# Token numbering and DRAM row layout for the expert block transfers and the combine loads

A Trainium2 kernel in raw Bass, reviewed for correctness before it was run.

## The reference

~~~python
import numpy as np
import jax
import jax.numpy as jnp
def _softmax(x, axis=-1):
    return jax.nn.softmax(x, axis=axis)
def _gelu(x):
    return jax.nn.gelu(x, approximate=True)
def _silu(x):
    return jax.nn.silu(x)
def _sigmoid(x):
    return jax.nn.sigmoid(x)
def _layernorm(x, axis=-1, eps=1e-05):
    m = jnp.mean(x, axis=axis, keepdims=True)
    v = jnp.var(x, axis=axis, keepdims=True)
    return (x - m) / jnp.sqrt(v + eps)
def _scatter_add(tgt, idx, src, axis=0):
    return tgt.at[idx].add(src)
def _segment_sum(src, seg, n):
    return jax.ops.segment_sum(src, seg, n)
kernel_name = 'mk_hybrid_d1_jaxref_r8_af849f'
def setup_inputs(seed: int=0):
    np.random.seed(seed)
    _w = jnp.asarray
    def _L0_attn_a_setup():
        import jax, jax.numpy as jnp
        import numpy as np
        N_HEADS, D_HEAD, D_EMBED = (16, 64, 128)
        BATCH, SEQ = (8, 128)
        WEIGHT_ALPHA = 1.0
        key = jax.random.key(seed)
        k1, k2, k3, k4, k5 = jax.random.split(key, 5)
        scale = WEIGHT_ALPHA / np.sqrt(D_EMBED)
        x = jax.random.normal(k1, (BATCH, SEQ, D_EMBED), dtype=jnp.float32)
        W_K = scale * jax.random.normal(k2, (N_HEADS, D_HEAD, D_EMBED), dtype=jnp.float32)
        W_Q = scale * jax.random.normal(k3, (N_HEADS, D_HEAD, D_EMBED), dtype=jnp.float32)
        W_V = scale * jax.random.normal(k4, (N_HEADS, D_HEAD, D_EMBED), dtype=jnp.float32)
        W_O = scale * jax.random.normal(k5, (D_EMBED, N_HEADS * D_HEAD), dtype=jnp.float32)
        return {'x': x, 'W_K': W_K, 'W_Q': W_Q, 'W_V': W_V, 'W_O': W_O}
    _L0_attn_a_in = _L0_attn_a_setup()
    def _L0_attn_b_setup():
        import jax, jax.numpy as jnp
        import numpy as np
        B, T, D = (2, 512, 128)
        H, DK, DV = (8, 128, 128)
        INTER = 512
        CHUNK = 128
        EPS = 1e-05
        def rmsnorm(x, w, eps=EPS):
            return x * jax.lax.rsqrt(jnp.mean(x * x, axis=-1, keepdims=True) + eps) * w
        def linear_attention(x, Wq, Wk, Wv, Wo, out_norm_w):
            b, t, d = x.shape
            n = t // CHUNK
            q = (x @ Wq).reshape(b, t, H, DK).transpose(0, 2, 1, 3)
            k = (x @ Wk).reshape(b, t, H, DK).transpose(0, 2, 1, 3)
            v = (x @ Wv).reshape(b, t, H, DV).transpose(0, 2, 1, 3)
            qc = q.reshape(b, H, n, CHUNK, DK).transpose(2, 0, 1, 3, 4)
            kc = k.reshape(b, H, n, CHUNK, DK).transpose(2, 0, 1, 3, 4)
            vc = v.reshape(b, H, n, CHUNK, DV).transpose(2, 0, 1, 3, 4)
            causal = jnp.tril(jnp.ones((CHUNK, CHUNK), dtype=bool))
            def step(S, qkv):
                qb, kb, vb = qkv
                attn = jnp.einsum('bhid,bhjd->bhij', qb, kb)
                attn = jnp.where(causal, attn, 0.0)
                o = jnp.einsum('bhij,bhjv->bhiv', attn, vb) + jnp.einsum('bhid,bhdv->bhiv', qb, S)
                S = S + jnp.einsum('bhid,bhiv->bhdv', kb, vb)
                return (S, o)
            S0 = jnp.zeros((b, H, DK, DV), x.dtype)
            _, o = jax.lax.scan(step, S0, (qc, kc, vc))
            o = o.transpose(1, 2, 0, 3, 4).reshape(b, H, t, DV)
            o = rmsnorm(o, out_norm_w)
            o = o.transpose(0, 2, 1, 3).reshape(b, t, H * DV)
            return o @ Wo
        key = jax.random.key(seed)
        ks = jax.random.split(key, 9)
        s = 0.02
        return {'hidden_states': jax.random.normal(ks[0], (B, T, D), jnp.float32), 'attn_norm_w': jnp.ones((D,), jnp.float32), 'Wq': jax.random.normal(ks[1], (D, H * DK), jnp.float32) * s, 'Wk': jax.random.normal(ks[2], (D, H * DK), jnp.float32) * s, 'Wv': jax.random.normal(ks[3], (D, H * DV), jnp.float32) * s, 'Wo': jax.random.normal(ks[4], (H * DV, D), jnp.float32) * s, 'attn_out_norm_w': jnp.ones((DV,), jnp.float32), 'mlp_norm_w': jnp.ones((D,), jnp.float32), 'Wgate': jax.random.normal(ks[5], (D, INTER), jnp.float32) * s, 'Wup': jax.random.normal(ks[6], (D, INTER), jnp.float32) * s, 'Wdown': jax.random.normal(ks[7], (INTER, D), jnp.float32) * s}
    _L0_attn_b_in = _L0_attn_b_setup()
    def _L0_ffn_setup():
        import jax, jax.numpy as jnp
        import numpy as np
        B, S, H, F, E, K = (4, 512, 128, 512, 8, 2)
        LN_EPS = 1e-05
        key = jax.random.key(seed)
        kx, kr, k1, k2 = jax.random.split(key, 4)
        x = jax.random.normal(kx, (B, S, H), dtype=jnp.float32)
        gamma = jnp.ones((H,), jnp.float32)
        beta = jnp.zeros((H,), jnp.float32)
        Wr = jax.random.normal(kr, (H, E), jnp.float32) * 0.02
        br = jnp.zeros((E,), jnp.float32)
        W1 = jax.random.normal(k1, (E, H, F), jnp.float32) * (1.0 / np.sqrt(H))
        b1 = jnp.zeros((E, F), jnp.float32)
        W2 = jax.random.normal(k2, (E, F, H), jnp.float32) * (1.0 / np.sqrt(F))
        b2 = jnp.zeros((E, H), jnp.float32)
        return {'x': x, 'gamma': gamma, 'beta': beta, 'Wr': Wr, 'br': br, 'W1': W1, 'b1': b1, 'W2': W2, 'b2': b2}
    _L0_ffn_in = _L0_ffn_setup()
    _d = {'L0_attn_a_x': _L0_attn_a_in['x'], 'L0_attn_a_W_K': _L0_attn_a_in['W_K'], 'L0_attn_a_W_Q': _L0_attn_a_in['W_Q'], 'L0_attn_a_W_V': _L0_attn_a_in['W_V'], 'L0_attn_a_W_O': _L0_attn_a_in['W_O'], 'L0_attn_b_attn_norm_w': _L0_attn_b_in['attn_norm_w'], 'L0_attn_b_Wq': _L0_attn_b_in['Wq'], 'L0_attn_b_Wk': _L0_attn_b_in['Wk'], 'L0_attn_b_Wv': _L0_attn_b_in['Wv'], 'L0_attn_b_Wo': _L0_attn_b_in['Wo'], 'L0_attn_b_attn_out_norm_w': _L0_attn_b_in['attn_out_norm_w'], 'L0_attn_b_mlp_norm_w': _L0_attn_b_in['mlp_norm_w'], 'L0_attn_b_Wgate': _L0_attn_b_in['Wgate'], 'L0_attn_b_Wup': _L0_attn_b_in['Wup'], 'L0_attn_b_Wdown': _L0_attn_b_in['Wdown'], 'L0_ffn_gamma': _L0_ffn_in['gamma'], 'L0_ffn_beta': _L0_ffn_in['beta'], 'L0_ffn_Wr': _L0_ffn_in['Wr'], 'L0_ffn_br': _L0_ffn_in['br'], 'L0_ffn_W1': _L0_ffn_in['W1'], 'L0_ffn_b1': _L0_ffn_in['b1'], 'L0_ffn_W2': _L0_ffn_in['W2'], 'L0_ffn_b2': _L0_ffn_in['b2']}
    _x0 = _d['L0_attn_a_x']
    _d['L0_attn_a_x'] = jax.random.normal(jax.random.fold_in(jax.random.key(seed), 1), (8, 512, 128), dtype=_x0.dtype)
    del _x0
    return _d
def reference(L0_attn_a_x, L0_attn_a_W_K, L0_attn_a_W_Q, L0_attn_a_W_V, L0_attn_a_W_O, L0_attn_b_attn_norm_w, L0_attn_b_Wq, L0_attn_b_Wk, L0_attn_b_Wv, L0_attn_b_Wo, L0_attn_b_attn_out_norm_w, L0_attn_b_mlp_norm_w, L0_attn_b_Wgate, L0_attn_b_Wup, L0_attn_b_Wdown, L0_ffn_gamma, L0_ffn_beta, L0_ffn_Wr, L0_ffn_br, L0_ffn_W1, L0_ffn_b1, L0_ffn_W2, L0_ffn_b2):
    def _L0_attn_a_ref(x, W_K, W_Q, W_V, W_O):
        import jax, jax.numpy as jnp
        import numpy as np
        N_HEADS, D_HEAD, D_EMBED = (16, 64, 128)
        BATCH, SEQ = (8, 128)
        WEIGHT_ALPHA = 1.0
        b, seq, _ = x.shape
        d_head = W_K.shape[1]
        k = jnp.einsum('ahe,bce->bach', W_K, x)
        q = jnp.einsum('ahe,bce->bach', W_Q, x)
        v = jnp.einsum('ahe,bce->bach', W_V, x)
        scores = jnp.einsum('bach,baCh->bacC', k, q)
        mask = jnp.tril(jnp.ones((seq, seq), dtype=scores.dtype))
        masked = jnp.tril(scores) - 10000000000.0 * (1.0 - mask)
        attn = jax.nn.softmax(masked / np.sqrt(d_head), axis=-1)
        z = jnp.einsum('bach,bacC->baCh', v, attn)
        z_flat = z.transpose(0, 2, 1, 3).reshape(b, seq, -1)
        out = jnp.einsum('ef,bcf->bce', W_O, z_flat)
        return out
    def _L0_attn_b_ref(hidden_states, attn_norm_w, Wq, Wk, Wv, Wo, attn_out_norm_w, mlp_norm_w, Wgate, Wup, Wdown):
        import jax, jax.numpy as jnp
        import numpy as np
        B, T, D = (2, 512, 128)
        H, DK, DV = (8, 128, 128)
        INTER = 512
        CHUNK = 128
        EPS = 1e-05
        def rmsnorm(x, w, eps=EPS):
            return x * jax.lax.rsqrt(jnp.mean(x * x, axis=-1, keepdims=True) + eps) * w
        def linear_attention(x, Wq, Wk, Wv, Wo, out_norm_w):
            b, t, d = x.shape
            n = t // CHUNK
            q = (x @ Wq).reshape(b, t, H, DK).transpose(0, 2, 1, 3)
            k = (x @ Wk).reshape(b, t, H, DK).transpose(0, 2, 1, 3)
            v = (x @ Wv).reshape(b, t, H, DV).transpose(0, 2, 1, 3)
            qc = q.reshape(b, H, n, CHUNK, DK).transpose(2, 0, 1, 3, 4)
            kc = k.reshape(b, H, n, CHUNK, DK).transpose(2, 0, 1, 3, 4)
            vc = v.reshape(b, H, n, CHUNK, DV).transpose(2, 0, 1, 3, 4)
            causal = jnp.tril(jnp.ones((CHUNK, CHUNK), dtype=bool))
            def step(S, qkv):
                qb, kb, vb = qkv
                attn = jnp.einsum('bhid,bhjd->bhij', qb, kb)
                attn = jnp.where(causal, attn, 0.0)
                o = jnp.einsum('bhij,bhjv->bhiv', attn, vb) + jnp.einsum('bhid,bhdv->bhiv', qb, S)
                S = S + jnp.einsum('bhid,bhiv->bhdv', kb, vb)
                return (S, o)
            S0 = jnp.zeros((b, H, DK, DV), x.dtype)
            _, o = jax.lax.scan(step, S0, (qc, kc, vc))
            o = o.transpose(1, 2, 0, 3, 4).reshape(b, H, t, DV)
            o = rmsnorm(o, out_norm_w)
            o = o.transpose(0, 2, 1, 3).reshape(b, t, H * DV)
            return o @ Wo
        x = hidden_states
        h = rmsnorm(x, attn_norm_w)
        x = x + linear_attention(h, Wq, Wk, Wv, Wo, attn_out_norm_w)
        h = rmsnorm(x, mlp_norm_w)
        x = x + jax.nn.silu(h @ Wgate) * (h @ Wup) @ Wdown
        return x
    def _L0_ffn_ref(x, gamma, beta, Wr, br, W1, b1, W2, b2):
        import jax, jax.numpy as jnp
        import numpy as np
        B, S, H, F, E, K = (4, 512, 128, 512, 8, 2)
        LN_EPS = 1e-05
        residual = x
        mu = jnp.mean(x, axis=-1, keepdims=True)
        var = jnp.var(x, axis=-1, keepdims=True)
        xn = (x - mu) * jax.lax.rsqrt(var + LN_EPS) * gamma + beta
        probs = jax.nn.softmax(xn @ Wr + br, axis=-1)
        scores, idx = jax.lax.top_k(probs, K)
        def expert_fn(w):
            W1_e, b1_e, W2_e, b2_e = w
            return jax.nn.relu(xn @ W1_e + b1_e) @ W2_e + b2_e
        full = jax.lax.map(expert_fn, (W1, b1, W2, b2))
        full = jnp.moveaxis(full, 0, 2)
        c = jnp.einsum('ef,efh->eh', jax.nn.relu(b1), W2) + b2
        c_total = c.sum(axis=0)
        sel_full = jnp.take_along_axis(full, idx[..., None], axis=2)
        c_sel = c[idx]
        output = jnp.sum(scores[..., None] * (sel_full - c_sel + c_total), axis=2)
        return residual + output
    x = L0_attn_a_x
    x = x + _L0_attn_a_ref(_layernorm(x, axis=-1), L0_attn_a_W_K, L0_attn_a_W_Q, L0_attn_a_W_V, L0_attn_a_W_O)
    x = x + _L0_ffn_ref(_layernorm(x, axis=-1), L0_ffn_gamma, L0_ffn_beta, L0_ffn_Wr, L0_ffn_br, L0_ffn_W1, L0_ffn_b1, L0_ffn_W2, L0_ffn_b2)
    x = x + _L0_attn_b_ref(_layernorm(x, axis=-1), L0_attn_b_attn_norm_w, L0_attn_b_Wq, L0_attn_b_Wk, L0_attn_b_Wv, L0_attn_b_Wo, L0_attn_b_attn_out_norm_w, L0_attn_b_mlp_norm_w, L0_attn_b_Wgate, L0_attn_b_Wup, L0_attn_b_Wdown)
    x = x + _L0_ffn_ref(_layernorm(x, axis=-1), L0_ffn_gamma, L0_ffn_beta, L0_ffn_Wr, L0_ffn_br, L0_ffn_W1, L0_ffn_b1, L0_ffn_W2, L0_ffn_b2)
    return x
_drawn_inputs = setup_inputs
def setup_inputs(seed=0):
    import zlib
    import numpy as np
    out = dict(_drawn_inputs(seed))
    spreads = {'L0_attn_b_attn_norm_w': (1.0, 0.2),
     'L0_attn_b_attn_out_norm_w': (1.0, 0.2),
     'L0_attn_b_mlp_norm_w': (1.0, 0.6),
     'L0_ffn_gamma': (1.0, 0.2),
     'L0_ffn_beta': (0.0, 0.1),
     'L0_ffn_br': (0.0, 0.1),
     'L0_ffn_b1': (0.0, 0.1),
     'L0_ffn_b2': (0.0, 0.1)}
    factors = {'L0_attn_b_Wgate': 8.0, 'L0_attn_b_Wup': 8.0, 'L0_attn_b_Wdown': 8.0}
    for name, (base, spread) in spreads.items():
        noise = np.random.default_rng([zlib.crc32(name.encode()), seed]).standard_normal(out[name].shape)
        drawn = base * np.exp(spread * noise) if base else spread * noise
        out[name] = jnp.asarray(drawn.astype(out[name].dtype))
    for name, factor in factors.items():
        out[name] = (out[name] * factor).astype(out[name].dtype)
    return out
~~~

## The kernel before

This version passed the check below.

Parts that the change does not touch are left out, as marked.

~~~python
import concourse.bass as bass
from concourse import mybir
from contextlib import ExitStack, contextmanager
f32 = mybir.dt.float32
bf16 = mybir.dt.bfloat16
f32r = mybir.dt.float32r
u32 = mybir.dt.uint32
i32 = mybir.dt.int32
ALU = mybir.AluOpType
ACT = mybir.ActivationFunctionType
AX = mybir.AxisListType
P = 128
B, T, D = 8, 512, 128
NT = T // P
EPS = 1e-5
START = 8
MASKED = -1e10
HUGE = 3e38
HA, DHA = 16, 64
ND = HA * NT
HB, DB = 8, 128
INTER = 512
E, F = 8, 512
FC = F // P
TOP = 2
BLK = 256
BT = BLK // P
MAX_BLOCKS = B * T // BLK
W = D + 2
REGION = B * T + BLK
def build_hybrid(nc, x, W_K, W_Q, W_V, W_O, attn_norm_w, Wq, Wk, Wv, Wo, out_norm_w, mlp_norm_w,
                 Wgate, Wup, Wdown, gamma, beta, Wr, br, W1, b1, W2, b2, out):
    root = ExitStack()
    with root:
        def sb(name, shape, dt=f32, at=root):
            return at.enter_context(nc.sbuf_tensor(name, shape, dt))
        def sem(name, at=root):
            if at is root:
                return at.enter_context(nc.semaphore(name))
            handle = nc.alloc_semaphore(name=name)
# ... lines 41 to 49 left out
        bank = [root.enter_context(nc.psum_tensor(f"bank{k}", [P, 512], f32)) for k in range(8)]
# ... lines 51 to 69 left out
        gates = sb("gates", [P, (B + 1) * NT, TOP])
        token = sb("token", [P, (B + 1) * NT])
        fill = sb("fill", [P, BT, W])
        blocks = sb("blocks", [P, E], i32)
        fill_at = sb("fill_at", [P, E], i32)
# ... lines 75 to 88 left out
        xg = nc.dram_tensor("expert_in", (E * REGION, W), f32, kind="Internal").ap()
        yg = nc.dram_tensor("expert_out", (TOP * B * T + BLK, D), f32, kind="Internal").ap()
# ... lines 91 to 104 left out
        with stage() as st:
# ... lines 106 to 121 left out
            CONSTS = 21
            with nc.Block() as block:
# ... lines 124 to 133 left out
                                     x[b].rearrange("(t p) e -> p t e", p=P)).then_inc(s_xload, 16)
                    sp.dma_start(W1_sb[:, :, :], W1.rearrange("e h f -> h e f")).then_inc(s_big, 16)
                    sp.dma_start(W2_sb[:, :, :, :], W2.rearrange("e (c f) h -> f e c h", f=P)).then_inc(s_big, 16)
                    sp.dma_start(Wv_sb, Wv).then_inc(s_big, 16)
                    sp.dma_start(Wgate_sb[:, :], Wgate).then_inc(s_big, 16)
                    sp.dma_start(Wup_sb[:, :], Wup).then_inc(s_big, 16)
                    sp.dma_start(Wdown_sb[:, :, :], Wdown.rearrange("(c f) d -> f c d", f=P)).then_inc(s_big, 16)
                    sp.dma_start(Wq_sb, Wq.rearrange("d (h k) -> d h k", k=DB)).then_inc(s_lin, 16)
                    sp.dma_start(Wk_sb, Wk.rearrange("d (h k) -> d h k", k=DB)).then_inc(s_lin, 16)
                    sp.dma_start(Wo_sb[:, :, :], Wo.rearrange("(h v) d -> v h d", v=DB)).then_inc(s_lin, 16)
                @block.gpsimd
                def _(pool):
                    nc.gpsimd.memset(zero[:, :], 0.0).then_inc(s_fill, 1)
                    nc.gpsimd.memset(zero_bf[:, :], 0.0).then_inc(s_fill, 1)
                    pool.wait_ge(s_fill, 2)
                    nc.gpsimd.affine_select(out=ident[:, :], in_=zero[:, :], compare_op=ALU.not_equal, fill=1.0,
                                            base=0, pattern=[[-1, P]], channel_multiplier=1).then_inc(s_const, 1)
                    nc.gpsimd.memset(mask[:, 0:T - P], 0.0).then_inc(s_const, 1)
                    nc.gpsimd.affine_select(out=mask[:, T - P:], in_=zero[:, :], compare_op=ALU.is_ge, fill=MASKED,
                                            base=0, pattern=[[-1, P]], channel_multiplier=1).then_inc(s_const, 1)
                    nc.gpsimd.affine_select(out=before_bf[:, :], in_=zero_bf[:, :], compare_op=ALU.is_ge, fill=1.0,
                                            base=0, pattern=[[-1, P]], channel_multiplier=1).then_inc(s_const, 1)
                    nc.gpsimd.affine_select(out=keep[:, :], in_=zero[:, :], compare_op=ALU.is_gt, fill=1.0,
                                            base=0, pattern=[[-1, P]], channel_multiplier=1).then_inc(s_const, 1)
                    nc.gpsimd.memset(half[:, :], -0.5).then_inc(s_const, 1)
                    nc.gpsimd.memset(eps[:, :], EPS).then_inc(s_const, 1)
                    nc.gpsimd.memset(per_dim[:, :], 1.0 / DB).then_inc(s_const, 1)
                    nc.gpsimd.memset(ones[:, :], 1.0).then_inc(s_const, 1)
                    nc.gpsimd.memset(unit[:, :], 1.0).then_inc(s_const, 1)
                    nc.gpsimd.memset(x_sb[:, B * NT:, :], 0.0).then_inc(s_const, 1)
                    nc.gpsimd.memset(z_sb[:, B * NT:, :], 0.0).then_inc(s_const, 1)
                    nc.gpsimd.iota(expert_id[:, :], pattern=[[1, E]], base=0, channel_multiplier=0,
                                   allow_small_or_imprecise_dtypes=True).then_inc(s_const, 1)
                    nc.gpsimd.iota(region_at[:, :], pattern=[[REGION, E]], base=0, channel_multiplier=0,
                                   allow_small_or_imprecise_dtypes=True).then_inc(s_const, 1)
                    nc.gpsimd.iota(full_blocks[:, :], pattern=[[BLK, MAX_BLOCKS]], base=0, channel_multiplier=0,
                                   allow_small_or_imprecise_dtypes=True).then_inc(s_const, 1)
                    nc.gpsimd.memset(ones_bf[:, :], 1.0).then_inc(s_const, 1)
                    nc.gpsimd.memset(gates[:, B * NT:, :], 0.0).then_inc(s_const, 1)
                    nc.gpsimd.memset(fill[:, :, 0:D], 0.0).then_inc(s_const, 1)
                    nc.gpsimd.memset(fill[:, :, D + 1], -1.0).then_inc(s_const, 1)
                    nc.gpsimd.iota(fill[:, :, D], pattern=[[P, BT]], base=(TOP - 1) * B * T, channel_multiplier=1,
                                   allow_small_or_imprecise_dtypes=True).then_inc(s_const, 1)
                    nc.gpsimd.iota(token[:, :], pattern=[[P, (B + 1) * NT]], base=0, channel_multiplier=1,
                                   allow_small_or_imprecise_dtypes=True).then_inc(s_const, 1)
                @block.scalar
                def _(act):
                    act.dma_start(rows[0:E * FC, :], b1.rearrange("e (c f) -> (e c) f", f=P)).then_inc(s_small, 16)
                    for k, v in enumerate((gamma, beta, attn_norm_w, out_norm_w, mlp_norm_w)):
                        act.dma_start(rows[E * FC + k:E * FC + k + 1, :],
                                      v.rearrange("(a n) -> a n", a=1)).then_inc(s_small, 16)
                    act.dma_start(b2_sb[:, :], b2).then_inc(s_small, 16)
                    act.dma_start(Wr_sb[:, :], Wr).then_inc(s_small, 16)
                    act.dma_start(br_sb[:, :], br.partition_broadcast(P)).then_inc(s_small, 16)
                    act.dma_start(wn_sb[:, :], attn_norm_w.partition_broadcast(P)).then_inc(s_small, 16)
                    job = 0
                    for dst, scale in ((WQT_hi, DHA ** -0.5), (WKT_hi, 1.0), (WVT_hi, 1.0), (WOT_sb, 1.0)):
                        for k in range(2):
                            act.wait_ge(s_prod, job + 1)
                            nc.scalar.activation(dst[:, 4 * k:4 * k + 4, :],
                                                 bank[job % 7][:, :].rearrange("p (h e) -> p h e", e=D),
                                                 ACT.Copy, scale=scale).then_inc(s_evac, 1)
                            job += 1
                @block.tensor
                def _(pe):
                    job = 0
                    pe.wait_ge(s_const, CONSTS)
                    for w, w_sb in enumerate((WQ_sb, WK_sb, WV_sb, WO_sb)):
                        pe.wait_ge(s_heads[w], 16)
                        for k in range(2):
                            if job >= 7:
                                pe.wait_ge(s_evac, job - 6)
                                pe.wait_ge(s_low, job - 6)
                            for m in range(4):
                                c = 4 * k + m
                                tile = WO_sb[:, c * P:(c + 1) * P] if w == 3 else w_sb[:, c, :]
                                mm = nc.tensor.transpose(bank[job % 7][:, m * P:(m + 1) * P], tile, ident[:, :])
                            mm.then_inc(s_prod, 1)
                            job += 1
                    pe.wait_ge(s_small, 160)
                    n = E * FC + 5
                    nc.tensor.transpose(bank[7][:, 0:n], rows[:, :], ident[0:n, 0:n]).then_inc(s_rows, 1)
                @block.vector
                def _(dve):
                    job = 0
                    for lo, hi, scale in ((WQT_lo, WQT_hi, DHA ** -0.5), (WKT_lo, WKT_hi, 1.0), (WVT_lo, WVT_hi, 1.0)):
                        for k in range(2):
# ... lines 221 to 229 left out
        LN, LN_LN, RMS = range(3)
        class Ahead:
# ... lines 232 to 262 left out
            def tiles(self, b, where=None):
                return (self.src if where is None else where)[:, bass.ds(b * NT, NT), :]
            def dve_stats(self, dve, b, u):
                for t in range(NT):
                    nc.vector.bn_stats(self.bn[:, u, t, :],
                                       self.src[:, bass.ds(b * NT + t, 1), :]).then_inc(self.stats, 1)
                dve.wait_ge(self.stats, START + b * NT + NT)
                dve.sem_inc(self.counted, 1)
# ... lines 271 to 284 left out
            def pool_rstd_first(self, pool, b, u):
                pw = [self.power[:, u, k, :] for k in range(8)]
                mean, var = self.mv[:, u, :, 0], self.mv[:, u, :, 1]
                TT = nc.gpsimd.tensor_tensor
# ... lines 289 to 301 left out
            def pool_rstd_second(self, pool, b, u):
                pw = [self.power[:, u, k, :] for k in range(8)]
                mean, var = self.mv[:, u, :, 0], self.mv[:, u, :, 1]
                TT = nc.gpsimd.tensor_tensor
# ... lines 306 to 316 left out
            def dve_y_to(self, dve, b, u, where):
                for t in range(NT):
                    nc.vector.tensor_scalar(where[:, bass.ds(b * NT + t, 1), :], self.src[:, bass.ds(b * NT + t, 1), :],
                                            self.mv[:, u, t, 0:1], self.power[:, u, 0, t:t + 1],
                                            ALU.subtract, ALU.mult).then_inc(self.y, 1)
            def dve_normalise(self, dve, b, u):
                dve.wait_ge(self.rstd, START + ((2 * b + 2) if self.kind == LN_LN else (b + 1)))
                for t in range(NT):
                    tile = self.src[:, bass.ds(b * NT + t, 1), :]
                    if self.kind == RMS:
                        nc.vector.tensor_scalar(self.xn_sb[:, u, t:t + 1, 0:D], tile, self.power[:, u, 5, t:t + 1], None,
# ... lines 328 to 332 left out
                if self.in_place:
                    for t in range(NT):
                        tile = self.src[:, bass.ds(b * NT + t, 1), :]
                        nc.vector.tensor_scalar(tile, tile, self.power[:, u, 6, t:t + 1], self.power[:, u, 7, t:t + 1],
                                                ALU.mult, ALU.subtract).then_inc(self.y, 1)
# ... lines 338 to 369 left out
        def matmul3(ps, lhsT_hi, lhsT_lo, rhs_hi, rhs_lo, stop=True):
            nc.tensor.matmul(ps, lhsT_hi, rhs_hi, start=True, stop=False)
            nc.tensor.matmul(ps, lhsT_hi, rhs_lo, start=False, stop=False)
            return nc.tensor.matmul(ps, lhsT_lo, rhs_hi, start=False, stop=stop)
        def begin(eng, *semaphores):
            for s in semaphores:
                eng.sem_inc(s, START)
        def each_row(eng, row):
            row(0, 0)
            row(1, 1)
            with eng.Fori(0, B // 2 - 2) as pair:
                row(pair * 2 + 2, 0)
                row(pair * 2 + 3, 1)
# ... lines 383 to 386 left out
        PRIMED = 16
# ... lines 388 to 395 left out
        class Route:
            LOGIT, RMAX, TOPS = 1, 2, 3 + NT
            TOPID = TOPS + 1 + NT
            IDS, IS_K, ROW_SEL = TOPID + 2, TOPID + 4, TOPID + 5
            PLACE, PICKED, SLOTF = ROW_SEL + 1, ROW_SEL + 3, ROW_SEL + 4
            DVE_STEPS = SLOTF
# ... lines 402 to 477 left out
            def dve_ids(self, dve, b, u):
                self.settle(dve, b, self.TOPID)
                nc.vector.tensor_copy(self.topidf[:, :, :], self.topid[:, :, :]).then_inc(self.step, 1)
                nc.vector.tensor_tensor(gates[:, bass.ds(b * NT, NT), :], self.top[:, :, 0:TOP],
                                        self.rrec[:, :, :].to_broadcast([P, NT, TOP]), ALU.mult).then_inc(self.step, 1)
            def dve_is_k(self, dve, b, u):
                self.settle(dve, b, self.IDS)
                nc.vector.tensor_copy(self.norm.xn_sb[:, u, :, D], token[:, bass.ds(b * NT, NT)]
                                      ).then_inc(self.tagged, 1)
                nc.vector.tensor_copy(self.norm.xn_sb[:, u, :, D + 1], self.topidf[:, :, 0]).then_inc(self.tagged, 1)
# ... lines 488 to 544 left out
            def pool_scatter_one(self, pool, u, t, k):
                pool.indirect_dma_start(
                    xg, bass.IndirectOffsetOnAxis(ap=self.slot[:, u, t, k:k + 1], axis=0),
                    self.norm.xn_sb[:, u, t, :], None).then_inc(self.scattered[u], 16)
            def pool_scatter(self, pool, b, u):
# ... lines 550 to 686 left out
        class Experts:
            def __init__(self, name, at, hid=None):
# ... lines 689 to 694 left out
                self.filled = [sem(f"{name}_x_filled_{of}", at) for of in ("sp", "act")]
                self.xb = sb(name + "_x_xb", [P, BT, W], at=at)
                self.second = sb(name + "_x_second", [P, BT], at=at)
                self.first = sb(name + "_x_first", [P, BT], at=at)
                self.next_token = sb(name + "_x_next_token", [P, BT], at=at)
                self.this_to = sb(name + "_x_this_to", [P, BT], at=at)
                self.to = sb(name + "_x_to", [P, BT], i32, at=at)
                self.xbT = sb(name + "_x_xbT", [P, BLK], at=at)
                self.hid = sb(name + "_x_hid", [P, FC, BLK], at=at) if hid is None else hid
                self.yb = sb(name + "_x_yb", [P, BT, D], at=at)
                self.bankX, self.bankH, self.bankY = bank[0], bank[1:1 + FC], bank[1 + FC]
                self.loaded = sem(name + "_x_block_loaded", at)
# ... lines 707 to 710 left out
                self.down_done = sem(name + "_x_down_done", at)
                self.y_ready = [sem(f"{name}_x_y_ready{t}", at) for t in range(BT)]
                self.first_ready = sem(name + "_x_first_ready", at)
                self.next_token_ready = sem(name + "_x_next_token_ready", at)
                self.this_to_ready = sem(name + "_x_this_to_ready", at)
                self.second_known = sem(name + "_x_second_known", at)
                self.to_ready = [sem(f"{name}_x_to_ready{t}", at) for t in range(BT)]
                self.stored = [sem(f"{name}_x_tile_stored{t}", at) for t in range(BT)]
                self.may_store = sem(name + "_x_may_store", at)
                self.name = name
            def each_block(self, eng, body, before=None):
                count = eng.alloc_register(self.name + "_block")
                dmas = eng.alloc_register(self.name + "_block_dmas")
                eng.reg_mov(count, START)
                eng.reg_mov(dmas, START)
                n = [eng.value_load(blocks[0:1, e:e + 1], min_val=1, max_val=MAX_BLOCKS) for e in range(E)]
                if before is not None:
                    before()
                for e in range(E):
                    with eng.Fori(0, n[e]) as i:
                        k, k16 = eng.snap(count), eng.snap(dmas)
                        body(e, i * BLK + e * REGION, k, k16)
                        eng.reg_add(count, count, 1)
                        eng.reg_add(dmas, dmas, 16)
                return eng.snap(count), eng.snap(dmas)
            def pe_count(self, pe, route):
                pe.wait_ge(route.run_ready, START + 2 * B + 2)
                pe.wait_ge(route.slot_ready, START + B)
                nc.tensor.matmul(bank[7][:, 0:E], ones_bf[:, :], run_bf[:, :], start=True,
                                 stop=True).then_inc(self.counted, 1)
            def dve_plan(self, dve):
                dve.wait_ge(self.counted, 1)
                nc.vector.tensor_copy(self.counts[:, :], bank[7][:, 0:E]).then_inc(self.plan_step, 1)
                dve.wait_ge(self.plan_step, 1)
                nc.vector.tensor_tensor(self.fillf[:, :], self.counts[:, :], region_at[:, :],
                                        ALU.add).then_inc(self.plan_step, 1)
                nc.vector.tensor_tensor(self.over[:, :, :],
                                        self.counts[:, :].unsqueeze(2).to_broadcast([P, E, MAX_BLOCKS]),
                                        full_blocks[:, :].unsqueeze(1).to_broadcast([P, E, MAX_BLOCKS]),
                                        ALU.is_gt).then_inc(self.plan_step, 1)
                dve.wait_ge(self.plan_step, 3)
                nc.vector.tensor_copy(fill_at[:, :], self.fillf[:, :]).then_inc(self.plan_ready, 1)
                nc.vector.tensor_reduce(self.nblocks[:, :], self.over[:, :, :], AX.X,
                                        ALU.add).then_inc(self.plan_step, 1)
                dve.wait_ge(self.plan_step, 4)
                nc.vector.tensor_scalar(blocks[:, :], self.nblocks[:, :], 1.0, None,
                                        ALU.max).then_inc(self.plan_ready, 1)
            def fill(self, eng, some, filled):
                eng.wait_ge(self.plan_ready, 2)
                for e in some:
                    first = eng.value_load(fill_at[0:1, e:e + 1], min_val=e * REGION, max_val=e * REGION + B * T)
                    eng.dma_start(xg[bass.ds(first, BLK), :].rearrange("(t p) d -> p t d", p=P),
                                  fill[:, :, :]).then_inc(filled, 16)
            def sp_work(self, sp, route):
                begin(sp, self.loaded)
                def load(row, k):
                    sp.wait_ge(self.transposed, k)
                    sp.wait_ge(self.next_token_ready, k)
                    sp.dma_start(self.xb[:, :, :], xg[bass.ds(row, BLK), :].rearrange("(t p) d -> p t d", p=P)
                                 ).then_inc(self.loaded, 16)
                def rows_written():
                    for filled in self.filled:
                        sp.wait_ge(filled, 16 * (E // 2))
                    for u in range(2):
                        sp.wait_ge(route.scattered[u], PRIMED + B // 2 * 16 * TOP * NT)
                end, _ = self.each_block(sp, lambda e, row, k, k16: load(row, k), rows_written)
                load(0, end)
            def pe_work(self, pe):
                begin(pe, self.transposed, *self.up_done, self.down_done)
                pe.wait_ge(self.plan_ready, 2)
                def transpose(k, k16):
                    pe.wait_ge(self.loaded, k16 + 16)
                    pe.wait_ge(self.xbT_ready, k)
                    for t in range(BT):
                        mm = nc.tensor.transpose(self.bankX[:, t * P:(t + 1) * P], self.xb[:, t, 0:D], ident[:, :])
                    mm.then_inc(self.transposed, 1)
                def expert(e, row, k, k16):
                    pe.wait_ge(self.xbT_ready, k + 1)
                    for c in range(FC):
                        pe.wait_ge(self.hid_ready[c], k)
                        nc.tensor.matmul(self.bankH[c][:, 0:BLK], W1_sb[:, e, c * P:(c + 1) * P], self.xbT[:, :],
                                         start=True, stop=True).then_inc(self.up_done[c], 1)
                    transpose(k + 1, k16 + 16)
                    pe.wait_ge(self.y_ready[BT - 1], k)
                    for t in range(BT):
                        for c in range(FC):
                            if t == 0:
                                pe.wait_ge(self.hid_ready[c], k + 1)
                            mm = nc.tensor.matmul(self.bankY[:, t * D:(t + 1) * D], self.hid[:, c, t * P:(t + 1) * P],
                                                  W2_sb[:, e, c, :], start=(c == 0), stop=(c == FC - 1))
                    mm.then_inc(self.down_done, 1)
                self.each_block(pe, expert, lambda: transpose(START, START))
            def act_work(self, act):
                begin(act, *self.hid_ready)
                act.wait_ge(self.plan_ready, 2)
                def relu(e, row, k, k16):
                    act.wait_ge(self.down_done, k)
                    for c in range(FC):
                        act.wait_ge(self.up_done[c], k + 1)
                        nc.scalar.activation(self.hid[:, c, :], self.bankH[c][:, 0:BLK], ACT.Relu,
                                             bias=b1_col[:, e * FC + c:e * FC + c + 1]
                                             ).then_inc(self.hid_ready[c], 1)
                self.each_block(act, relu)
            def dve_work(self, dve):
# ... lines 815 to 817 left out
                def prepare(e, k, k16):
                    dve.wait_ge(self.transposed, k + 1)
                    nc.vector.tensor_scalar(self.xbT[:, :], self.bankX[:, 0:BLK], gamma_col, beta_col, ALU.mult,
                                            ALU.add).then_inc(self.xbT_ready, 1)
                    dve.wait_ge(self.loaded, k16 + 16)
                    dve.wait_ge(self.this_to_ready, k)
                    nc.vector.tensor_copy(self.first[:, :], self.xb[:, :, D + 1]).then_inc(self.first_ready, 1)
                    nc.vector.tensor_copy(self.next_token[:, :], self.xb[:, :, D]).then_inc(self.next_token_ready, 1)
                def finish(e, row, k, k16):
                    dve.wait_ge(self.first_ready, k + 1)
# ... lines 828 to 830 left out
                    dve.wait_ge(self.second_known, k + 1)
                    for t in range(BT):
                        dve.wait_ge(self.to_ready[t], k)
                    nc.vector.tensor_tensor(self.this_to[:, :], self.second[:, :], self.next_token[:, :],
# ... lines 835 to 838 left out
                    dve.wait_ge(self.this_to_ready, k + 1)
                    for t in range(BT):
                        dve.wait_ge(self.stored[t], k16 + (PRIMED - START))
                        nc.vector.tensor_copy(self.to[:, t:t + 1],
# ... lines 843 to 846 left out
            def pool_work(self, pool):
                prime(pool, *self.stored)
                pool.wait_ge(self.plan_ready, 2)
                def store(e, row, k, k16):
                    for t in range(BT):
                        pool.wait_ge(self.y_ready[t], k + 1)
                        pool.wait_ge(self.to_ready[t], k + 1)
                        pool.sem_inc(self.may_store, 1)
                        pool.indirect_dma_start(yg, bass.IndirectOffsetOnAxis(ap=self.to[:, t:t + 1], axis=0),
                                                self.yb[:, t, :], None).then_inc(self.stored[t], 16)
                _, end16 = self.each_block(pool, store)
                for t in range(BT):
                    pool.wait_ge(self.stored[t], end16 + (PRIMED - START))
                    pool.sem_inc(self.may_store, 1)
        with stage() as st:
            PAIRS, HALVES = HA // 2, HA
# ... lines 863 to 877 left out
            folding = Folding(st, free, prob[:, 1, :, :].rearrange("p a s -> p (a s)")[:, 0:HB * D]
                              .rearrange("p (h e) -> p h e", e=D))
            experts = Experts("f1", st, hid=prob[:, 0, :, :].rearrange("p a s -> p (a s)")[:, 0:FC * BLK]
                              .rearrange("p (c s) -> p c s", s=BLK))
            route = Route("f1", st, bankQ)
            xnT_ready = sem("a_xnT_ready", st)
# ... lines 884 to 896 left out
            AHEAD_STATS, AHEAD_RSTD, AHEAD_NORM, AHEAD_TR = 0, 1, 3, 5
            X_ADD, ROUTE_STATS, ROUTE_RSTD, ROUTE_NORM, ROUTE_TR, ROUTE_LOGITS, ROUTE_RANK = 3, 4, 5, 7, 9, 11, 15
            ROUTE_DVE = {11: (route.dve_logit, route.dve_rmax, route.dve_shift),
# ... lines 900 to 902 left out
            SCATTER_AT = (0, 2, 3, 4, 7, 8, 9, 10)
# ... lines 904 to 908 left out
            ORDER = [("big", 0), ("big", 1), ("small", 0), ("small", 1)]
            AT = {"small": 0, "big": 1}
            with nc.Block() as block:
# ... lines 912 to 1106 left out
                def _(dve):
# ... lines 1108 to 1125 left out
                    def x_add(b):
                        dve.wait_ge(row_done, START + b + 1)
                        tiles = x_sb[:, bass.ds(b * NT, NT), :]
                        nc.vector.tensor_tensor(tiles, tiles, bankO[:, :].rearrange("p (t e) -> p t e", e=D),
                                                ALU.add).then_inc(x_done, 1)
# ... lines 1131 to 1206 left out
                        scatter_too = not first and not is_row(b, 1)
                        for n in range(HALVES):
                            if n >= 1:
                                scale_V(b, n - 1)
                            elif not first:
                                scale_V(b - 1, HALVES - 1)
                            if n == AHEAD_RSTD and not last:
                                ahead.pool_rstd(pool, b + 1, 1 - u)
                            if not first and n == ROUTE_RSTD:
                                route.norm.pool_rstd_first(pool, b - 1, 1 - u)
                            if not first and n == ROUTE_RSTD + 1:
                                route.norm.pool_rstd_second(pool, b - 1, 1 - u)
                            if scatter_too and n in SCATTER_AT:
                                t, k = divmod(SCATTER_AT.index(n), TOP)
                                if n == SCATTER_AT[0]:
                                    route.pool_may_scatter(pool, b - 2)
                                route.pool_scatter_one(pool, u, t, k)
                    each_row(pool, row)
                    scale_V(B - 1, HALVES - 1)
                    route.pool_scatter(pool, B - 2, 0)
                    route.norm.pool_rstd(pool, B - 1, 1)
                    route.pool_scatter(pool, B - 1, 1)
                    experts.pool_work(pool)
                @block.sync
                def _(sp):
                    experts.fill(sp, range(E // 2), experts.filled[0])
                    experts.sp_work(sp, route)
        head_weights.close()
        class Combine:
            def __init__(self, name, at, ring):
                self.ring = ring
                self.rows = sb(name + "_crows", [P, ring, TOP, NT, D], at=at)
                self.loaded = [sem(f"{name}_rows_loaded{u}", at) for u in range(ring)]
                self.added = sem(name + "_experts_added", at)
                self.all_added = sem(name + "_row_added", at)
                self.of_sp = self.loaded
                self.of_dve = (self.added,)
            def load(self, sp, b, u, of=None):
                if not isinstance(b, int) or b >= self.ring:
                    sp.wait_ge(self.added, START + (b + 1 - self.ring) * TOP * NT)
                for k in range(TOP):
                    first = (b if of is None else of) * T + k * B * T
                    sp.dma_start(self.rows[:, u, k, :, :],
                                 yg[bass.ds(first, T), :].rearrange("(t p) d -> p t d", p=P)
                                 ).then_inc(self.loaded[u], 16)
            def dve_add(self, dve, b, u, k):
                if k == 0:
                    dve.wait_ge(self.loaded[u], START + (b - u) * (16 * TOP // self.ring) + 16 * TOP)
                else:
                    dve.wait_ge(self.added, START + b * TOP * NT + k * NT)
                for t in range(NT):
                    tile = x_sb[:, bass.ds(b * NT + t, 1), :]
                    nc.vector.scalar_tensor_tensor(
                        out=tile, in0=self.rows[:, u, k, t:t + 1, :], scalar=gates[:, bass.ds(b * NT + t, 1), k],
                        in1=tile, op0=ALU.mult, op1=ALU.add).then_inc(self.added, 1)
            def dve_complete(self, dve, b):
                dve.wait_ge(self.added, START + (b + 1) * TOP * NT)
                dve.sem_inc(self.all_added, 1)
        def combine_stage():
            with stage() as st:
                RING = 4
                combine = Combine("c", st, RING)
                with nc.Block() as block:
                    @block.sync
                    def _(sp):
                        begin(sp, *combine.of_sp)
                        for b in range(RING):
                            combine.load(sp, b, b)
                        with sp.Fori(0, B // RING - 1) as pass_:
                            for u in range(RING):
                                combine.load(sp, pass_ * RING + RING + u, u)
                    @block.vector
                    def _(dve):
                        begin(dve, *combine.of_dve)
                        with dve.Fori(0, B // RING) as pass_:
                            for u in range(RING):
                                for k in range(TOP):
                                    combine.dve_add(dve, pass_ * RING + u, u, k)
                    @block.scalar
                    def _(act):
                        with act.Fori(0, B) as b:
                            act.wait_ge(combine.added, START + (b + 1) * TOP * NT)
                            act.dma_start(out[bass.ds(b, 1)].rearrange("o (t p) e -> p (o t) e", p=P),
                                          x_sb[:, bass.ds(b * NT, NT), :]).then_inc(s_store, 16)
                        act.wait_ge(s_store, 16 * B)
        def linear_attention_stage():
            with stage() as st:
                ahead = Ahead("b", st, LN_LN, x_sb, attn_norm_col, None, want_htok=True, split=True, whole=False)
                NS = 2 * NT
                FAR, NEAR, EXTRA_STEPS = NS, 4, 2
# ... lines 1297 to 1317 left out
                TR_AT, NORM_AT, HTOK_AT, Y_AT, C_AT = 2, 0, 1, 3, 7
                COMBINE_AT, STATS_AT, RSTD_AT = (4, 5), 6, (6, 7)
# ... lines 1320 to 1324 left out
                with nc.Block() as block:
# ... lines 1326 to 1506 left out
                    def _(dve):
# ... lines 1508 to 1527 left out
                        def add_head(b, s, m):
                            g, i = group_chunk(s)
                            n = b * NS + s
                            tile = z_sb[:, bass.ds(b * NT + i, 1), :]
                            if m == 0:
                                dve.wait_ge(root_ready, START + n + 1)
# ... lines 1534 to 1592 left out
        def mlp_stage():
            with stage() as st:
                ahead = Ahead("m", st, RMS, z_sb, mlp_norm_col, None, want_sum=True)
                C = INTER // P
# ... lines 1597 to 1607 left out
                x_complete = sem("m_x_complete", st)
                def each_row_of_m(eng, row):
                    row(0, 0)
                    row(1, 1)
                    with eng.Fori(0, B // 2 - 1) as pair:
                        row(pair * 2 + 2, 0)
                        row(pair * 2 + 3, 1)
                with nc.Block() as block:
# ... lines 1616 to 1676 left out
                    def _(dve):
# ... lines 1678 to 1692 left out
                        def row(b, u):
# ... lines 1694 to 1715 left out
                            dve.wait_ge(ahead.sum, START + b + 1)
                            nc.vector.tensor_tensor(x_sb[:, bass.ds(b * NT, NT), :], ahead.sum_sb[:, u, :, :],
                                                    bankD[u][:, :].rearrange("p (t e) -> p t e", e=D),
                                                    ALU.add).then_inc(x_done, 1)
# ... lines 1720 to 1757 left out
_INS = ["L0_attn_a_x", "L0_attn_a_W_K", "L0_attn_a_W_Q", "L0_attn_a_W_V", "L0_attn_a_W_O",
# ... lines 1759 to 1762 left out
def kernel(**inputs):
# ... lines 1764 to 1769 left out
    for name in _INS:
        a = _np.ascontiguousarray(inputs[name])
        arrays[f"in_{name}_dram"] = a
        args.append(nc.dram_tensor(f"in_{name}_dram", a.shape, _mybir.dt.from_np(a.dtype), kind="ExternalInput").ap())
    args.append(nc.dram_tensor("out_dram", (B, T, D), f32, kind="ExternalOutput").ap())
# ... lines 1775 to 1778 left out
~~~

## The change

The change renumbers tokens so that the NT tokens held by one partition of a batch row have consecutive ids: id = b*T + p*NT + t instead of b*T + t*P + p. Combine loads then read NT neighbouring rows of `yg` per partition as one contiguous run. Expert block loads and fill writes on `xg` likewise map BT neighbouring rows to one partition. The aim is fewer, longer DMA runs with the same arithmetic and the same synchronisation.

~~~diff
--- before.py
+++ after.py
@@ -173,9 +173,9 @@
                     nc.gpsimd.memset(fill[:, :, 0:D], 0.0).then_inc(s_const, 1)
                     nc.gpsimd.memset(fill[:, :, D + 1], -1.0).then_inc(s_const, 1)
                     nc.gpsimd.iota(fill[:, :, D], pattern=[[P, BT]], base=(TOP - 1) * B * T, channel_multiplier=1,
                                    allow_small_or_imprecise_dtypes=True).then_inc(s_const, 1)
-                    nc.gpsimd.iota(token[:, :], pattern=[[P, (B + 1) * NT]], base=0, channel_multiplier=1,
+                    nc.gpsimd.iota(token[:, :], pattern=[[T, B + 1], [1, NT]], base=0, channel_multiplier=NT,
                                    allow_small_or_imprecise_dtypes=True).then_inc(s_const, 1)
                 @block.scalar
                 def _(act):
                     act.dma_start(rows[0:E * FC, :], b1.rearrange("e (c f) -> (e c) f", f=P)).then_inc(s_small, 16)
@@ -758,16 +758,16 @@
             def fill(self, eng, some, filled):
                 eng.wait_ge(self.plan_ready, 2)
                 for e in some:
                     first = eng.value_load(fill_at[0:1, e:e + 1], min_val=e * REGION, max_val=e * REGION + B * T)
-                    eng.dma_start(xg[bass.ds(first, BLK), :].rearrange("(t p) d -> p t d", p=P),
+                    eng.dma_start(xg[bass.ds(first, BLK), :].rearrange("(p t) d -> p t d", t=BT),
                                   fill[:, :, :]).then_inc(filled, 16)
             def sp_work(self, sp, route):
                 begin(sp, self.loaded)
                 def load(row, k):
                     sp.wait_ge(self.transposed, k)
                     sp.wait_ge(self.next_token_ready, k)
-                    sp.dma_start(self.xb[:, :, :], xg[bass.ds(row, BLK), :].rearrange("(t p) d -> p t d", p=P)
+                    sp.dma_start(self.xb[:, :, :], xg[bass.ds(row, BLK), :].rearrange("(p t) d -> p t d", t=BT)
                                  ).then_inc(self.loaded, 16)
                 def rows_written():
                     for filled in self.filled:
                         sp.wait_ge(filled, 16 * (E // 2))
@@ -1246,9 +1246,9 @@
                     sp.wait_ge(self.added, START + (b + 1 - self.ring) * TOP * NT)
                 for k in range(TOP):
                     first = (b if of is None else of) * T + k * B * T
                     sp.dma_start(self.rows[:, u, k, :, :],
-                                 yg[bass.ds(first, T), :].rearrange("(t p) d -> p t d", p=P)
+                                 yg[bass.ds(first, T), :].rearrange("(p t) d -> p t d", t=NT)
                                  ).then_inc(self.loaded[u], 16)
             def dve_add(self, dve, b, u, k):
                 if k == 0:
                     dve.wait_ge(self.loaded[u], START + (b - u) * (16 * TOP // self.ring) + 16 * TOP)
~~~

## The check

The check is the build for the chip, then a run in the instruction-level simulator with its race detector on. The run must end, and the outputs must be finite and agree with the reference within bounds. The ways it can end:

A. it passes
B. a data race: two accesses to the same memory (SBUF, PSUM or DRAM) that nothing orders, a PSUM bank conflict among them
C. a semaphore race: a wait that different increments can meet, or an increment or clear that is not ordered with a wait and can change what the wait sees
D. deadlock or hang: instructions wait on each other for ever, whether the build finds the cycle, the simulator stops, or the run times out
E. NaN or inf turns up in an output or on the way
F. wrong values: finite, but they differ from the reference by more than the check allows
G. a read of memory that was never written or still holds another tile's data, or an access out of bounds
H. the build refuses the kernel: no space, an operand or instruction that the hardware rules do not allow, or a check of the builder such as low-precision accumulation
I. the chip stops the program with an error

## The review, before the run

**Token id against combine layout (highest risk).** The new iota gives `token[p, b*NT+t] = T*b + t + NT*p`.
- `dve_is_k` copies `token[:, bass.ds(b * NT, NT)]` into column D of `xn_sb`, so the id travels with the row through `xg` into `xb`.
- The store puts the result at `yg[id]` or `yg[id + B*T]`.
- `Combine.load` reads from `b*T + k*B*T` with `"(p t) d -> p t d", t=NT`, so `rows[p, t]` is row `p*NT + t`. This is the same formula.
- Example: p=5, t=2, b=1 gives id 512+20+2=534, and the load puts row 534-512=22=5*4+2 at (5, 2).
- `dve_add` pairs it with `x_sb[p, b*NT+t]` and `gates[p, b*NT+t, k]`, the tile the id came from.
- `x_sb` keeps its `(t p)` layout from input to output. The id is only a label, so this is safe.

**Range.** The largest id is 4096+3+508=4607, as before. Row b still owns ids [512b, 512b+512), so each combine load covers exactly its own tokens. All ids are exact in f32.

**Block load.** `xb[p, t]` is now row `2p+t` of the block.
- The transpose, both matmuls, `yb[:, t]`, `first`, `next_token` and `to[:, t]` all index the same (p, t). Order inside a block therefore does not matter.
- The scatter slot comes from the rank, not from the id.

**Fill rows.** `fill[p, t, D] = 4096 + 128t + p` is unchanged.
- It now lands at offset j = 2p+t, so offset j carries spare id 128*(j%2) + j//2. This is a bijection on 0..255.
- With the -1 marker the destination should be 8192 + 0..255, inside `TOP*B*T + BLK` = 8448 rows. No row repeats within a block.
- Fill still covers [count, count+256), so the last block reads no unwritten row.

**Spare rows across blocks.** Tile 1 of block k and tile 0 of block k+1 can be in flight together, because `to_ready[0]` follows only `stored[0]`.
- They overlap in spare rows only if block k+1 also holds fill rows, which needs an expert with at most 256 rows.
- The average is 8192/8=1024 rows. Logit spread is about 0.23 and bias spread about 0.1, so every expert should have at least two blocks.
- With one full block between, the DVE has waited on `stored[1]` of block k before it releases tile 0 of block k+2.
- A one-block expert would have been exposed before for counts below 128 and is now exposed for nearly any partial count. This is a small residual race risk.

**Semaphores.** No increment or wait changed. The iota still adds one to `s_const`, so `CONSTS = 21` holds. Each DMA still adds 16 to `loaded`, `filled` or `rows_loaded`. The waits in `load`, `dve_add` and `rows_written` therefore count as before, over every trip.

**Buffer reuse.** `xb` is still guarded by `transposed` and `next_token_ready`. `rows` is still guarded by `added`. The byte footprint of every rearranged transfer is unchanged: 256 rows of `xg`, 512 rows of `yg`, and the same SBUF tiles. No PSUM access changed.

**DMA shapes.** 256 = 128*2 and 512 = 128*4, so the rearranges resolve p to 128. On the SBUF side dim 0 is still the partition. Each partition run is contiguous: 260 floats for a block, 512 for a combine load. Descriptor counts fall.

**Least trusted place.** The iota has pattern `[[T, B + 1], [1, NT]]`, two dims of 9*4=36 elements, while `token[:, :]` has one free dim of 36. The visible iotas all use one pattern dim. If the builder insists on equal rank, it refuses. The element count agrees and the values run in row-major order, so a flat output should receive column b*4+t correctly.

**Numerics.** Each token's matmuls and the order of its two additions are unchanged.

Chances: A 0.87, B 0.03, C 0.01, D 0.01, E 0.01, F 0.02, G 0.01, H 0.04, I 0.00.

Forecast: A.

## The result

The version failed with a data race.

~~~text
RaceCondition: Single-core race (core 0)
WRITE(expert_out) without proper synchronization with prior op WRITE(expert_out) that updates f1_x_tile_stored1 to 480, but this WRITE only waited on f1_x_tile_stored1 >= 464. Both are SDMA packets (numbered per (queue, engine) ring, over the whole run, in the order their producers registered them): prior is packet #125 on SWDGE queue 0 (qPoolDynamic) engine 12; current is packet #126 on SWDGE queue 0 (qPoolDynamic) engine 11: different SDMA engines of one queue, and nothing but a waited semaphore orders packets across engines. Remedy: wait the earlier DMA's semaphore before issuing the later  [cut]
Prior Instruction I-10307 :  PL DMACopy out=[dt.float32@expert_out_set:[[128, 8448], [1, 128]]] in=[dt.float32@f1_x_yb_set+128:[[256, 128], [1, 128]], dt.int32@f1_x_to_set+1:[[2, 128], [1, 1]], R[Pool_last_index_10305]] queue=qPoolDynamic mode=Copy oob_is_err=True cce_op=AluOpType.bypass single_packet=False ant_dge_precooked=False  update:S[f1_x_tile_stored1]+=16
Current Instruction I-10328 :  PL DMACopy out=[dt.float32@expert_out_set:[[128, 8448], [1, 128]]] in=[dt.float32@f1_x_yb_set:[[256, 128], [1, 128]], dt.int32@f1_x_to_set:[[2, 128], [1, 1]], R[Pool_last_index_10326]] queue=qPoolDynamic mode=Copy oob_is_err=True cce_op=AluOpType.bypass single_packet=False ant_dge_precooked=False  update:S[f1_x_tile_stored0]+=16
~~~

## The repair

A later version passed the same check. Against the failing version:

~~~diff
--- before.py
+++ after.py
@@ -753,26 +753,26 @@
                 nc.vector.tensor_reduce(self.nblocks[:, :], self.over[:, :, :], AX.X,
                                         ALU.add).then_inc(self.plan_step, 1)
                 dve.wait_ge(self.plan_step, 4)
                 nc.vector.tensor_scalar(blocks[:, :], self.nblocks[:, :], 1.0, None,
                                         ALU.max).then_inc(self.plan_ready, 1)
             def fill(self, eng, some, filled):
                 eng.wait_ge(self.plan_ready, 2)
                 for e in some:
                     first = eng.value_load(fill_at[0:1, e:e + 1], min_val=e * REGION, max_val=e * REGION + B * T)
-                    eng.dma_start(xg[bass.ds(first, BLK), :].rearrange("(p t) d -> p t d", t=BT),
+                    eng.dma_start(xg[bass.ds(first, BLK), :].rearrange("(t p) d -> p t d", p=P),
                                   fill[:, :, :]).then_inc(filled, 16)
             def sp_work(self, sp, route):
                 begin(sp, self.loaded)
                 def load(row, k):
                     sp.wait_ge(self.transposed, k)
                     sp.wait_ge(self.next_token_ready, k)
-                    sp.dma_start(self.xb[:, :, :], xg[bass.ds(row, BLK), :].rearrange("(p t) d -> p t d", t=BT)
+                    sp.dma_start(self.xb[:, :, :], xg[bass.ds(row, BLK), :].rearrange("(t p) d -> p t d", p=P)
                                  ).then_inc(self.loaded, 16)
                 def rows_written():
                     for filled in self.filled:
                         sp.wait_ge(filled, 16 * (E // 2))
                     for u in range(2):
                         sp.wait_ge(route.scattered[u], PRIMED + B // 2 * 16 * TOP * NT)
                 end, _ = self.each_block(sp, lambda e, row, k, k16: load(row, k), rows_written)
                 load(0, end)
             def pe_work(self, pe):
~~~

## Which parts matter

Each of these was run through the same check:

- only the part of the repair at lines 762 to 762 (from `eng.dma_start(xg[bass.ds(first, BLK), :].rearrange("(p t) d -> p t d",`) of the failing version: failed with a data race, as before
- only the part of the repair at lines 769 to 769 (from `sp.dma_start(self.xb[:, :, :], xg[bass.ds(row, BLK), :].rearrange("(p `) of the failing version: passed the check

## Why

**Who writes what.** Each block of 256 rows is stored by two indirect DMAs from Pool, tile 0 then tile 1, into `yg` (`expert_out`). Real rows go to a place fixed by token and choice, so no two of them should meet. Padding rows come from `fill`. Their id is 4096 plus 0..255 and their marker is -1, so by the size of `yg` (`TOP * B * T + BLK` rows) they go to the spare rows 8192..8447. All experts share those 256 spare rows.

**What orders the stores.** Pool waits for `to_ready[t]`. The DVE writes `to[:, t]` after `dve.wait_ge(self.stored[t], k16 + (PRIMED - START))`. `dmas` starts at `START` and grows by 16, so block i (from 0) waits for 16 + 16i.
- The DVE reached 464 on `stored1` for block 28, whose tile 1 store then raises it to 480. That store is the prior write.
- The current write is tile 0 of block 29. For it the DVE waits on `stored[0]` only; its last wait on `stored1` is still 464.

So nothing in the code shown orders tile 1 of one block against tile 0 of the next. This was already so before the change, and did no harm while their rows were disjoint.

**Which blocks they are.** In one loop body, tile 0 is emitted before tile 1. Here the tile 0 store (I-10328) has a higher number than the tile 1 store (I-10307). Read as emission order, this puts the current write in a later expert's loop: block 28 ends one expert and block 29 begins the next. Real rows cannot meet, so both tiles must hold padding. The next expert therefore has fewer than 256 rows and only one block.

**What the change did.** Let the earlier expert's last block hold r real rows and the next expert's only block hold c.
- With `"(t p) d -> p t d"`, tile 0 is offsets 0..127. It holds padding only if c < 128.
- With `"(p t) d -> p t d"`, tile 0 is the even offsets and tile 1 the odd ones. Nearly any partial block now has padding in both.
- Tile 1 of block 28 holds fill indices j = o - r for odd o. Tile 0 of block 29 holds j = o - c for even o. When r and c differ in parity and neither set is empty, both contain the same smallest j (0 or 1), hence the same spare row.

**The repair.** The single-part runs decide. Restoring the `xb` load alone passed; restoring the `fill` write alone failed as before. The load decides which offsets share a tile. The fill line only relabels spare ids: with it restored, j names spare row j, and the same two sets of j still meet. The new iota and the combine load stay in the passing version and have no part in the fault.

The repair removes the overlap for these inputs. It adds no wait, so a one-block expert with c < 128 could still collide with its predecessor's tile 1 (not run). A structural cure would wait for both `stored` semaphores of the previous block before releasing tile 0, or give neighbouring blocks separate spare rows (not run).

**Not settled.** No expert counts are printed. The passing runs fit 128 ≤ c < 256, but also r ≤ c < 128, which leaves disjoint spare ids under the old split. The exact row is not shown, and part of the code that computes `to` is left out.

## On a chip

On a chip the two writes are indeed unordered: the Trainium skill's DMA page says nothing orders DMAs across the 16 engines except a completion semaphore. The contested rows are spare rows from 8192 up, and `Combine.load` reads rows 0..8191 for batch rows 0 to B - 1, so by the code shown the outputs should not change and only the checker objects. No chip run is shown.

## The review in hindsight

The review found the mechanism and then priced it away. Under spare rows it wrote that tile 1 of block k and tile 0 of block k+1 can be in flight together, and that a one-block expert is "now exposed for nearly any partial count". It closed this with "every expert should have at least two blocks" and gave B 0.03.

That step rested on an average of 1024 rows and two spreads and was not worked out, although its own numbers were enough to show that it was not safe. With logit spread 0.23 and bias spread 0.1, an expert whose bias is two spreads low sits about 0.9 logit spreads down. Entering the top two of eight takes roughly 0.7 spreads, so it needs about 1.5 to 1.6. That is near 6 per cent of 4096 tokens, or about 250 rows: one partial block.

The code also hints at it: `ALU.max` with 1.0 provides for an expert with no rows at all. The least-trusted place was the iota, which was harmless.

## What to carry to other kernels

When a change alters which rows of a block fall in which tile, recheck every pair of stores that may be in flight together; unchanged semaphores do not help if the old layout kept their destinations apart. Count padding and scrap rows as destinations, because the race detector flags writes to them even if nobody reads them. If safety depends on how data is distributed, work out the tail, not the mean, or add an order that does not depend on it.
